# A change to a kernel

A Trainium2 kernel in Tile for eight cores. Each change is traced through the code before it is run; then its result is given, and at the end why.

## The inputs

From the reference program:

~~~python
kernel_name = 'mk_seq_postln_d1_jaxref_r8_3d1f8f'
~~~

The reference program's inputs, by name, type and shape, before any split over the cores:

~~~text
L0_attn_x: bfloat16 [16, 256, 128]
L0_attn_u_w: bfloat16 [128, 384]
L0_attn_u_b: bfloat16 [384]
L0_attn_v_w: bfloat16 [128, 384]
L0_attn_v_b: bfloat16 [384]
L0_attn_o_w: bfloat16 [384, 128]
L0_attn_o_b: bfloat16 [128]
L0_attn_pos_w: bfloat16 [1, 64]
L0_attn_pos_b: bfloat16 [64]
L0_attn_lw0: bfloat16 [64, 64]
L0_attn_lb0: bfloat16 [64]
L0_attn_lw1: bfloat16 [64, 64]
L0_attn_lb1: bfloat16 [64]
L0_attn_lw2: bfloat16 [64, 64]
L0_attn_lb2: bfloat16 [64]
L0_attn_out_w: bfloat16 [64, 384]
L0_attn_out_b: bfloat16 [384]
L0_ffn_slot_query: bfloat16 [1, 16, 128]
L0_ffn_d_Wq: bfloat16 [128, 128]
L0_ffn_d_Wk: bfloat16 [128, 128]
L0_ffn_d_Wv: bfloat16 [128, 128]
L0_ffn_d_Wo: bfloat16 [128, 128]
L0_ffn_d_bq: bfloat16 [128]
L0_ffn_d_bk: bfloat16 [128]
L0_ffn_d_bv: bfloat16 [128]
L0_ffn_d_bo: bfloat16 [128]
L0_ffn_c_Wq: bfloat16 [128, 128]
L0_ffn_c_Wk: bfloat16 [128, 128]
L0_ffn_c_Wv: bfloat16 [128, 128]
L0_ffn_c_Wo: bfloat16 [128, 128]
L0_ffn_c_bq: bfloat16 [128]
L0_ffn_c_bk: bfloat16 [128]
L0_ffn_c_bv: bfloat16 [128]
L0_ffn_c_bo: bfloat16 [128]
L0_ffn_e_ln_g: bfloat16 [16, 128]
L0_ffn_e_ln_b: bfloat16 [16, 128]
L0_ffn_e_W1: bfloat16 [16, 128, 512]
L0_ffn_e_b1: bfloat16 [16, 512]
L0_ffn_e_Wg: bfloat16 [16, 128, 512]
L0_ffn_e_bg: bfloat16 [16, 512]
L0_ffn_e_W2: bfloat16 [16, 512, 128]
L0_ffn_e_b2: bfloat16 [16, 128]
~~~

## The kernel

This version passes the check below.

~~~python
import contextlib
import numpy as np
import ml_dtypes
from concourse import mybir
from concourse.libnrt import PhysicalAddress, get_dma_mask_from_physical, logical_to_physical_core_id
BF = mybir.dt.bfloat16
H16 = mybir.dt.float16
F32 = mybir.dt.float32
ACTF = mybir.ActivationFunctionType
ALU = mybir.AluOpType
AX = mybir.AxisListType
def input_shard_spec():
    every = ("core_a", "core_b", "hbm")
    spec = {"L0_attn_x": (every, None, None)}
    for n in ("W1", "Wg", "W2"):
        spec["L0_ffn_e_" + n] = (every, None, None)
    for n in ("ln_g", "ln_b", "b1", "bg", "b2"):
        spec["L0_ffn_e_" + n] = (every, None)
    return spec
def _tables():
    p = np.arange(128)
    tt = np.arange(2)
    n = 2 * p[:, None] + tt[None, :]
    f = np.arange(256)
    th = 2 * np.pi * (f + 0.5) / 512.0
    ang = n[:, :, None] * th[None, None, :]
    fwd = np.concatenate([np.cos(ang), np.sin(ang)], axis=2) / 16
    tcol = (2 * p[None, :] + tt[:, None]).reshape(-1)
    fi = (np.arange(2)[None, :] * 128 + p[:, None])
    ang2 = th[fi][:, :, None] * tcol[None, None, :]
    c2, s2 = np.cos(ang2), np.sin(ang2)
    inv = np.stack([c2, -c2, s2], axis=2)
    ident = np.eye(128)
    cen = ident - 1.0 / 128
    ones = np.ones((128, 128))
    hq = p[:, None, None] // 16 + 8 * np.arange(2)[None, :, None]
    mask_hc = (np.arange(128)[None, None, :] // 8 == hq).astype(float)
    sel = (p[:, None] % 16 == np.arange(16)[None, :]).astype(float)
    mask_ch = (p[:, None] // 8 == np.arange(16)[None, :]).astype(float)
    blk = np.zeros((128, 256))
    blk[:16] = (np.arange(256)[None, :] // 16 == np.arange(16)[:, None])
    misc = np.concatenate([cen, -ident, ones, mask_hc.reshape(128, 256), sel, mask_ch, blk], axis=1)
    g = 0.99 ** n
    gn = np.concatenate([g, 8 * g], axis=1).astype(np.float32)
    h = lambda a: np.ascontiguousarray(a.astype(np.float16))
    return h(fwd.reshape(128, -1)), h(inv.reshape(128, -1)), h(ident), h(misc), gn
def kernel(tc, ins, outs):
    nc = tc.nc
    full = lambda v: v[tuple(slice(None) for _ in v.shape)]
    A = {k[len("L0_attn_"):]: full(v) for k, v in ins.items() if k.startswith("L0_attn_")}
    E = {k[len("L0_ffn_"):]: full(v) for k, v in ins.items() if k.startswith("L0_ffn_")}
    out = outs[0]
    t_fwd, t_inv, t_id, t_misc, t_gn = _tables()
    d_fwd = nc.inline_tensor(t_fwd, name="tab_fwd")
    d_inv = nc.inline_tensor(t_inv, name="tab_inv")
    d_id = nc.inline_tensor(t_id, name="tab_id")
    d_misc = nc.inline_tensor(t_misc, name="tab_misc")
    d_gn = nc.inline_tensor(t_gn, name="tab_gn")
    G = [list(range(8))]
    mm = nc.tensor.matmul
    V, S, P = nc.vector, nc.scalar, nc.gpsimd
    with (
        tc.sbuf_pool(name="const", bufs=1) as cp,
        tc.sbuf_pool(name="work", bufs=1) as wp,
        tc.psum_pool(name="psum", bufs=8) as pp,
    ):
        def ps(shape, dt=F32):
            return pp.tile(shape, dt, name="ps", tag="ps")
        def sb(name, shape, dt=H16):
            return wp.tile(shape, dt, name=name)
        SP, AC, PO = nc.sync, nc.scalar, nc.gpsimd
        def load(eng, name, shape, src, dt=BF, **kw):
            t = cp.tile(shape, dt, name=name)
            eng.dma_start(out=t[:], in_=src, **kw)
            return t
        col = lambda ap: ap.unsqueeze(1)
        row = lambda ap: ap.unsqueeze(0)
        recv1 = sb("recv1", [128, 8, 4])
        recvk = [sb(f"recvk{b}", [128, 8, 2]) for b in range(2)]
        recv2 = sb("recv2", [128, 8, 4])
        ev = [sb(f"ev{b}", [128, 8, 256], BF) for b in range(2)]
        wbc = load(SP, "wbc", [128, 64], A["pos_w"][0, :].partition_broadcast(128))
        bbc = load(SP, "bbc", [128, 64], A["pos_b"].partition_broadcast(128))
        tn = sb("tn", [128, 2], F32)
        PO.iota(tn[:], [[1, 2]], base=0, channel_multiplier=2, allow_small_or_imprecise_dtypes=True)
        identh = load(SP, "identh", [128, 128], d_id[:, :], H16)
        lw, lb = [None] * 3, [None] * 3
        lw[0] = load(SP, "lw0", [64, 64], A["lw0"])
        lb[0] = load(SP, "lb0", [128, 64], A["lb0"].partition_broadcast(128))
        xt = load(SP, "xt", [128, 2, 256], A["x"].rearrange("b (p q) d -> p b (q d)", q=2))
        lw[1] = load(PO, "lw1", [64, 64], A["lw1"])
        lb[1] = load(PO, "lb1", [128, 64], A["lb1"].partition_broadcast(128))
        S.preload_act_table_set("silu_and_others")
        zt = sb("zt", [128, 512], BF)
        V.memset(zt[:], 0.0)
        vb = cp.tile([128, 384], BF, name="vb")
        V.memset(vb[:], 0.0)
        SP.dma_start(out=vb[0:1, :], in_=row(A["v_b"]))
        vw = load(SP, "vw", [128, 384], A["v_w"])
        e0 = sb("e0", [128, 128], BF)
        V.memset(e0[:], 0.0)
        V.memset(e0[0:1, :], 1.0)
        lw[2] = load(SP, "lw2", [64, 64], A["lw2"])
        lb[2] = load(SP, "lb2", [128, 64], A["lb2"].partition_broadcast(128))
        ow = load(SP, "ow", [128, 3, 128], A["o_w"].rearrange("(t p) d -> p t d", p=128))
        fwd = load(SP, "fwd", [128, 2, 512], d_fwd[:, :].rearrange("p (t f) -> p t f", t=2), H16)
        gn = load(SP, "gn", [128, 4], d_gn[:, :], F32)
        half = sb("half", [128, 1], F32)
        V.memset(half[:], 0.5)
        epst = sb("epst", [128, 1], F32)
        V.memset(epst[:], 1e-5)
        ones16 = sb("ones16", [1, 16])
        V.memset(ones16[:], 1.0)
        va = []
        for b in range(2):
            va.append(sb(f"va{b}", [128, 2, 132]))
            V.memset(va[b][:, :, 128:132], 1.0)
        uw = load(SP, "uw", [128, 384], A["u_w"])
        ub = load(SP, "ub", [128, 3], A["u_b"].rearrange("(t p) -> p t", p=128), allow_slow_non_contiguous=True)
        ob = load(SP, "ob", [128, 1], col(A["o_b"]), allow_slow_non_contiguous=True)
        w65 = cp.tile([65, 384], BF, name="w65")
        SP.dma_start(out=w65[0:64, :], in_=A["out_w"])
        SP.dma_start(out=w65[64:65, :], in_=row(A["out_b"]))
        inv = load(SP, "inv", [128, 2, 3, 256], d_inv[:, :].rearrange("p (a b t) -> p a b t", a=2, b=3), H16)
        sq = load(SP, "sq", [16, 128], E["slot_query"].rearrange("o s d -> (o s) d"))
        W = {n: load(SP, n, [128, 128], E[n]) for n in ("d_Wq", "d_Wk")}
        dbq = load(SP, "dbq", [128, 1], col(E["d_bq"]), allow_slow_non_contiguous=True)
        misc = load(SP, "misc", [128, t_misc.shape[1]], d_misc[:, :], H16)
        o = 0
        def cut(w):
            nonlocal o
            o += w
            return misc[:, o - w:o]
        cen, nident, ones, mask_hc, sel, mask_ch, blk = [cut(w) for w in (128, 128, 128, 256, 16, 16, 256)]
        mask_hc = mask_hc.rearrange("p (t c) -> p t c", t=2)
        W["d_Wv"] = load(SP, "d_Wv", [128, 128], E["d_Wv"])
        wo2 = cp.tile([128, 2, 128], BF, name="wo2")
        SP.dma_start(out=wo2[:, 0], in_=E["d_Wo"])
        SP.dma_start(out=wo2[:, 1], in_=E["c_Wo"])
        dbv = load(SP, "dbv", [128, 1], col(E["d_bv"]), allow_slow_non_contiguous=True)
        dbo = load(SP, "dbo", [128, 1], col(E["d_bo"]), allow_slow_non_contiguous=True)
        for n in ("c_Wq", "c_Wk", "c_Wv"):
            W[n] = load(SP, n, [128, 128], E[n])
        cbq = load(SP, "cbq", [128, 1], col(E["c_bq"]), allow_slow_non_contiguous=True)
        cbv = load(SP, "cbv", [128, 1], col(E["c_bv"]), allow_slow_non_contiguous=True)
        cbo = load(SP, "cbo", [128, 1], col(E["c_bo"]), allow_slow_non_contiguous=True)
        lng = load(SP, "lng", [128, 2], E["e_ln_g"].rearrange("e d -> d e"), allow_slow_non_contiguous=True)
        lnb = load(SP, "lnb", [128, 2], E["e_ln_b"].rearrange("e d -> d e"), allow_slow_non_contiguous=True)
        w1g = cp.tile([128, 2, 2, 512], BF, name="w1g")
        SP.dma_start(out=w1g[:, :, 0], in_=E["e_W1"].rearrange("e d f -> d e f"))
        SP.dma_start(out=w1g[:, :, 1], in_=E["e_Wg"].rearrange("e d f -> d e f"))
        b1g = cp.tile([16, 128], BF, name="b1g")
        SP.dma_start(out=b1g[0:8, :], in_=E["e_b1"].rearrange("e (t p) -> (e t) p", p=128))
        SP.dma_start(out=b1g[8:16, :], in_=E["e_bg"].rearrange("e (t p) -> (e t) p", p=128))
        w2 = load(SP, "w2", [128, 2, 4, 128], E["e_W2"].rearrange("e (t p) d -> p e t d", p=128))
        eb2 = load(SP, "eb2", [1, 256], row(E["e_b2"].rearrange("e d -> (e d)")))
        eb2c = load(SP, "eb2c", [128, 2], E["e_b2"].rearrange("e d -> d e"), allow_slow_non_contiguous=True)
        ET = mybir.EngineType
        with contextlib.ExitStack() as stack:
            cc = stack.enter_context(tc.collective(
                replica_groups=G, shared_outs=[recv1[:], recvk[0][:], recvk[1][:], recv2[:], ev[0][:], ev[1][:]], sems=8))
            manual = stack.enter_context(contextlib.ExitStack())
            manual.enter_context(tc.manual_schedule(engines={ET.Activation, ET.PE, ET.DVE, ET.Pool}))
            T = nc.tensor.transpose
            hs = [sb(f"h{i}", [128, 2, 64]) for i in range(4)]
            ss = [[sb(f"ss{i}{t}", [128, 1], F32) for t in range(2)] for i in range(4)]
            rt = [[sb(f"rt{i}{t}", [128, 1], F32) for t in range(2)] for i in range(4)]
            iv = [[sb(f"iv{i}{t}", [128, 1], F32) for t in range(2)] for i in range(4)]
            rT = [[sb(f"rT{i}{t}", [64, 128]) for t in range(2)] for i in range(3)]
            junk = sb("junk", [128, 64])
            xT = sb("xT", [128, 512], BF)
            v = sb("v", [128, 4, 384])
            uT = sb("uT", [128, 3, 512])
            vsp = sb("vsp", [128, 2, 2, 2, 384])
            identb = sb("identb", [128, 128], BF)
            hp, pn = {}, {}
            def m_ss(i, t):
                V.tensor_tensor_reduce(junk[:], hs[i][:, t], hs[i][:, t], 1.0, 0.0, ALU.mult, ALU.add, ss[i][t][:])
                P.tensor_tensor(rt[i][t][:], ss[i][t][:], half[:], ALU.pow)
            def m_tr(i, t):
                hp[i, t] = ps([64, 128], H16)
                T(hp[i, t][:], hs[i][:, t], identh[:])
            def m_relu(i, t):
                V.tensor_scalar(rT[i][t][:], hp[i, t][:], 0.0, 8.0, ALU.max, ALU.mult)
            def m_mm(i, t):
                pn[i, t] = ps([128, 64])
                mm(pn[i, t][:], rT[i][t][:], lw[i][:], start=True, stop=True)
            def m_add(i, t):
                V.tensor_scalar(rt[i][t][:], rt[i][t][:], 8e-8, None, ALU.add)
            def m_inv(i, t):
                V.reciprocal(iv[i][t][:], rt[i][t][:])
            def m_next(i, t):
                V.scalar_tensor_tensor(hs[i + 1][:, t], pn[i, t][:], iv[i][t][:], lb[i][:], ALU.mult, ALU.add)
            def emit_xT(b):
                xp = ps([128, 256], BF)
                for t in range(2):
                    T(xp[:, t * 128:(t + 1) * 128], xt[:, b, t * 128:(t + 1) * 128], identb[:])
                S.copy(xT[:, b * 256:(b + 1) * 256], xp[:])
            pvs = {}
            def v_bias(j):
                pvs[j] = ps([128, 384])
                mm(pvs[j][:], e0[:], vb[:], start=True, stop=False)
            def emit_v(j):
                mm(pvs[j][:], xT[:, j * 128:(j + 1) * 128], vw[:], start=False, stop=True)
                S.activation(v[:, j, :], pvs[j][:], ACTF.Silu)
            pus = {}
            def u_mm(ct):
                pus[ct] = ps([128, 512])
                mm(pus[ct][:], uw[:, ct * 128:(ct + 1) * 128], xT[:], start=True, stop=True)
            def u_act(ct):
                S.activation(uT[:, ct, :], pus[ct][:], ACTF.Silu, bias=ub[:, ct:ct + 1])
            pfv = {}
            def vsp_mm(b, ft, k):
                pfv[b, ft, k] = pf = ps([128, 384])
                for t in range(2):
                    mm(pf[:], fwd[:, t, k * 256 + ft * 128:k * 256 + ft * 128 + 128], v[:, b * 2 + t, :],
                       start=(t == 0), stop=(t == 1))
            def vsp_copy(b, ft, k):
                S.copy(vsp[:, b, ft, k, :], pfv[b, ft, k][:])
            def emit_vsp(b, ft, k):
                vsp_mm(b, ft, k)
                vsp_copy(b, ft, k)
            def warm(n):
                pd = ps([128, 512])
                for _ in range(n):
                    mm(pd[:, 0:256], zt[:, 0:128], zt[:, 0:256], start=True, stop=True)
            owc = sb("owc", [128, 3, 128])
            csum = sb("csum", [128, 5], F32)
            cjunk = sb("cjunk", [128, 128])
            xTb = sb("xTb", [128, 512])
            def center_sum(src, c):
                S.activation(cjunk[:], src, ACTF.Identity, scale=-1.0 / 128, accum_out=csum[:, c:c + 1])
            def center(dst, src, c):
                center_sum(src, c)
                P.tensor_scalar(dst, src, csum[:, c:c + 1], None, ALU.add)
            warm(11)
            for t in range(2):
                V.scalar_tensor_tensor(hs[0][:, t], wbc[:], tn[:, t:t + 1], bbc[:], ALU.mult, ALU.add)
            S.copy(identb[:], identh[:])
            for t in range(2):
                m_ss(0, t)
                m_tr(0, t)
            warm(2)
            m_relu(0, 0)
            m_mm(0, 0)
            fill = [
                (lambda: (emit_xT(0), v_bias(0)), lambda: (emit_xT(1), emit_v(0), v_bias(1))),
                (lambda: (emit_v(1), center_sum(ow[:, 0], 0), v_bias(2)), lambda: (emit_v(2), center_sum(ow[:, 1], 1), v_bias(3))),
                (lambda: (emit_v(3), u_mm(0), center_sum(ow[:, 2], 2)), lambda: emit_vsp(0, 0, 0)),
            ]
            for i in range(3):
                m_add(i, 0)
                m_relu(i, 1)
                m_mm(i, 1)
                m_inv(i, 0)
                m_next(i, 0)
                if i == 0:
                    warm(2)
                if i < 2:
                    m_tr(i + 1, 0)
                fill[i][0]()
                m_add(i, 1)
                m_ss(i + 1, 0)
                m_inv(i, 1)
                if i < 2:
                    m_relu(i + 1, 0)
                    m_mm(i + 1, 0)
                m_next(i, 1)
                if i < 2:
                    m_tr(i + 1, 1)
                m_ss(i + 1, 1)
                fill[i][1]()
            sqT = sb("sqT", [128, 16])
            wkT = sb("wkT", [128, 128], BF)
            qs = sb("qs", [128, 16])
            qblk = sb("qblk", [128, 16, 16])
            qt = sb("qt", [128, 256])
            oc0, zc0 = sb("oc0", [128, 16]), sb("zc0", [128, 16])
            dbqs, cbqs = sb("dbqs", [128, 1], F32), sb("cbqs", [128, 1], F32)
            ccol = sb("ccol", [128, 1], F32)
            w1s = sb("w1s", [128, 2, 2, 512])
            def prep_slots_a():
                P.tensor_scalar(dbqs[:], dbq[:], 8 ** -0.5, None, ALU.mult)
                psq = ps([128, 16])
                mm(psq[:], sq[:], identh[0:16, 0:16], start=True, stop=True)
                S.copy(sqT[:], psq[:])
                pk = ps([128, 128], BF)
                T(pk[:], W["d_Wk"][:], identb[:])
                S.copy(wkT[:], pk[:])
            def prep_slots_b():
                pq = ps([128, 16])
                mm(pq[:], W["d_Wq"][:], sqT[:], start=True, stop=True)
                S.activation(qs[:], pq[:], ACTF.Identity, bias=dbqs[:], scale=8 ** -0.5)
            def prep_slots_q():
                P.tensor_tensor(qblk[:], qs[:].unsqueeze(1).to_broadcast([128, 16, 16]),
                                mask_ch.unsqueeze(2).to_broadcast([128, 16, 16]), ALU.mult)
            def prep_slots_c():
                pqt = ps([128, 256])
                mm(pqt[:], wkT[:], qblk[:].rearrange("c h q -> c (h q)"), start=True, stop=True)
                S.copy(qt[:], pqt[:])
            def prep_o_a():
                pc0 = ps([128, 16])
                mm(pc0[:], sq[:], identh[0:16, 0:16], start=True, stop=False)
                mm(pc0[:], wo2[:, 0], dbv[:].to_broadcast([128, 16]), start=False, stop=True)
                S.activation(oc0[:], pc0[:], ACTF.Identity, bias=dbo[:])
            def prep_col():
                pcc = ps([128, 1])
                mm(pcc[:], wo2[:, 1], cbv[:], start=True, stop=True)
                S.activation(ccol[:], pcc[:], ACTF.Identity, bias=cbo[:])
            def prep_o_b():
                pc1 = ps([128, 16])
                mm(pc1[:], cen, oc0[:], start=True, stop=True)
                S.copy(zc0[:], pc1[:])
            g65 = sb("g65", [128, 2, 65])
            h3r = sb("h3r", [128, 2, 64])
            V.tensor_copy(g65[:, :, 64:65], gn[:, 0:2].unsqueeze(2))
            V.tensor_scalar(h3r[:], hs[3][:], 0.0, None, ALU.max)
            emit_vsp(0, 0, 1)
            u_act(0)
            emit_vsp(0, 1, 0)
            emit_vsp(0, 1, 1)
            for t in range(2):
                m_add(3, t)
                m_inv(3, t)
                V.tensor_scalar(g65[:, t, 0:64], h3r[:, t], iv[3][t][:], gn[:, 2 + t:3 + t], ALU.mult, ALU.mult)
            asp = sb("asp", [128, 2, 2, 384])
            gf = sb("gf", [65, 512])
            vsp_mm(1, 0, 0)
            for c in range(3):
                P.tensor_scalar(owc[:, c], ow[:, c], csum[:, c:c + 1], None, ALU.add)
            for k in range(2):
                gp = ps([65, 256])
                for t in range(2):
                    mm(gp[:], g65[:, t, :], fwd[:, t, k * 256:(k + 1) * 256], start=(t == 0), stop=(t == 1))
                (V.tensor_copy if k == 0 else S.copy)(gf[:, k * 256:(k + 1) * 256], gp[:])
            vsp_copy(1, 0, 0)
            V.tensor_scalar(xTb[:], xT[:], ob[:], None, ALU.add)
            vsp_mm(1, 0, 1)
            for ft in range(2):
                for k in range(2):
                    pa = ps([128, 384])
                    mm(pa[:], gf[:, k * 256 + ft * 128:k * 256 + (ft + 1) * 128], w65[:], start=True, stop=True)
                    if (ft, k) != (0, 0):
                        S.copy(asp[:, ft, k, :], pa[:])
                    else:
                        V.tensor_copy(asp[:, ft, k, :], pa[:])
            prod = sb("prod", [128, 2, 2, 4, 384])
            psum1 = sb("psum1", [128, 2, 2, 384])
            gated = sb("gated", [128, 3, 512])
            woc = sb("woc", [128, 2, 128])
            x1T = sb("x1T", [128, 512])
            qT = sb("qT", [128, 512])
            def emit_prod(b, ft):
                for k in range(2):
                    V.tensor_tensor(prod[:, b, ft, 2 * k:2 * k + 2], vsp[:, b, ft],
                                    asp[:, ft, k].unsqueeze(1).to_broadcast([128, 2, 384]), ALU.mult)
            def emit_sum(ft):
                P.tensor_tensor(psum1[:, ft, 0], prod[:, 1, ft, 0], prod[:, 1, ft, 3], ALU.subtract)
                V.tensor_tensor(psum1[:, ft, 1], prod[:, 1, ft, 1], prod[:, 1, ft, 2], ALU.add)
            pinv = {}
            def inv0(ct, ft):
                if ft == 0:
                    pinv[0, ct] = ps([128, 256])
                for i, k in enumerate((0, 2, 2, 1)):
                    mm(pinv[0, ct][:], prod[:, 0, ft, i, ct * 128:(ct + 1) * 128], inv[:, ft, k, :],
                       start=(ft == 0 and i == 0), stop=(ft == 1 and i == 3))
            def inv1(ct, ft):
                if ft == 0:
                    pinv[1, ct] = ps([128, 256])
                for i in range(2):
                    mm(pinv[1, ct][:], psum1[:, ft, i, ct * 128:(ct + 1) * 128], inv[:, ft, 2 * i, :],
                       start=(ft == 0 and i == 0), stop=(ft == 1 and i == 1))
            def emit_gate(b, ct):
                V.tensor_tensor(gated[:, ct, b * 256:(b + 1) * 256], pinv[b, ct][:], uT[:, ct, b * 256:(b + 1) * 256], ALU.mult)
            def rstd(dst, var, scale=1.0):
                S.activation(dst, var, ACTF.Ln, bias=epst[:], scale=scale)
                S.activation(dst, dst, ACTF.Exp, scale=-0.5)
            def centred_var(po, nm):
                var = sb("var" + nm, [128, 2], F32)
                sqj = sb("sqj" + nm, [128, 2, 128], BF)
                for t in range(2):
                    S.activation(sqj[:, t], po[t][:], ACTF.Square, scale=128 ** -0.5, accum_out=var[:, t:t + 1])
                return var
            pos, zs, rx, pxT = {}, {}, {}, {}
            def ln1_mm(b):
                pos[b] = po = [ps([128, 128]) for t in range(2)]
                for t in range(2):
                    sl = slice((b * 2 + t) * 128, (b * 2 + t + 1) * 128)
                    mm(po[t][:], xTb[:, sl], cen, start=True, stop=False)
                    for ct in range(3):
                        mm(po[t][:], gated[:, ct, sl], owc[:, ct, :], start=False, stop=(ct == 2))
            def ln1_stat(b):
                zs[b] = sb(f"zs{b}", [128, 2, 128])
                var = centred_var(pos[b], f"x{b}")
                rx[b] = sb(f"rx{b}", [128, 2], F32)
                S.copy(zs[b][:, 0], pos[b][0][:])
                S.activation(rx[b][:], var[:], ACTF.Ln, bias=epst[:])
                S.copy(zs[b][:, 1], pos[b][1][:])
                S.activation(rx[b][:], rx[b][:], ACTF.Exp, scale=-0.5)
            dgr = {}
            def ln1_dgr(b):
                dgr[b] = sb(f"dgr{b}", [128, 2, 128])
                V.tensor_scalar(dgr[b][:, 0], identh[:], rx[b][:, 0:1], None, ALU.mult)
                if b:
                    S.activation(dgr[b][:, 1], identh[:], ACTF.Copy, scale=rx[b][:, 1:2])
                else:
                    V.tensor_scalar(dgr[b][:, 1], identh[:], rx[b][:, 1:2], None, ALU.mult)
            def ln1_tr(b):
                pxT[b] = ps([128, 2, 128])
                for t in range(2):
                    mm(pxT[b][:, t], zs[b][:, t], dgr[b][:, t], start=(t == 0), stop=(t == 1))
            def ln1_out(b):
                (S.copy if b else V.tensor_copy)(x1T[:, b * 256:(b + 1) * 256], pxT[b][:].rearrange("d t n -> d (t n)"))
            vsp_copy(1, 0, 1)
            emit_prod(0, 0)
            emit_vsp(1, 1, 0)
            emit_vsp(1, 1, 1)
            prep_slots_a()
            u_mm(1)
            u_act(1)
            emit_prod(0, 1)
            emit_prod(1, 0)
            inv0(0, 0)
            inv0(1, 0)
            inv0(2, 0)
            emit_sum(0)
            prep_slots_b()
            u_mm(2)
            u_act(2)
            S.preload_act_table_set("natural_log_exp_and_others")
            emit_prod(1, 1)
            emit_sum(1)
            prep_slots_q()
            for c in range(2):
                center(woc[:, c], wo2[:, c], 3 + c)
            for ct in range(3):
                inv0(ct, 1)
                emit_gate(0, ct)
            for ct in range(3):
                inv1(ct, 0)
            inv1(0, 1)
            emit_gate(1, 0)
            inv1(1, 1)
            prep_slots_c()
            ln1_mm(0)
            ln1_stat(0)
            inv1(2, 1)
            for ct in range(1, 3):
                emit_gate(1, ct)
            ln1_dgr(0)
            w2T = [sb(f"w2T{e}", [128, 512], BF) for e in range(2)]
            wk2 = [sb(f"wk2{e}", [128, 4, 128]) for e in range(2)]
            pw = {}
            def prep_w2T(e):
                pw[e] = ps([128, 512], BF)
                for t in range(4):
                    T(pw[e][:, t * 128:(t + 1) * 128], w2[:, e, t, :], identb[:])
            def prep_w2c(e):
                S.copy(w2T[e][:], pw[e][:])
            def prep_wk2(e):
                pk = ps([128, 4, 128])
                for t in range(4):
                    mm(pk[:, t, :], w2T[e][:, t * 128:(t + 1) * 128], W["c_Wk"][:], start=(t == 0), stop=(t == 3))
                (V.tensor_copy if e else S.copy)(wk2[e][:], pk[:])
            mask_chs = sb("mask_chs", [128, 16, 16])
            P.tensor_scalar(cbqs[:], cbq[:], 8 ** -0.5, None, ALU.mult)
            P.tensor_copy(mask_chs[:], mask_ch.unsqueeze(2).to_broadcast([128, 16, 16]))
            P.tensor_scalar(w1s[:, 0].rearrange("p m f -> p (m f)"), w1g[:, 0].rearrange("p m f -> p (m f)"),
                            lng[:, 0:1], None, ALU.mult)
            ln1_mm(1)
            ln1_tr(0)
            prep_w2T(0)
            ln1_out(0)
            ln1_stat(1)
            ln1_dgr(1)
            aT = sb("aT", [128, 16, 2])
            psc, dmx, pst, pTs, dg, py, yms = {}, {}, {}, {}, {}, {}, {}
            def sa_scores(b):
                bs = slice(b * 256, (b + 1) * 256)
                psc[b] = ps([128, 2, 256])
                for t in range(2):
                    mm(psc[b][:, t, :], qt[:, t * 128:(t + 1) * 128], x1T[:, bs], start=(t == 0), stop=(t == 1))
            def sa_scoresT(b):
                pst[b] = ps([128, 2, 256])
                for t in range(2):
                    mm(pst[b][:, t, :], x1T[:, b * 256 + t * 128:b * 256 + (t + 1) * 128], qt[:], start=(t == 0), stop=False)
            def sa_v(b):
                pv2 = ps([128, 2, 128])
                for t in range(2):
                    mm(pv2[:, t, :], x1T[:, b * 256 + t * 128:b * 256 + (t + 1) * 128], W["d_Wv"][:], start=(t == 0), stop=(t == 1))
                S.copy(va[b][:, :, 0:128], pv2[:])
            def sa_max(b):
                mx = sb(f"dmx{b}", [128, 2], F32)
                V.tensor_reduce(mx[:], psc[b][:], AX.X, ALU.max)
                dmx[b] = mx
            def sa_exp(b):
                dg = sb(f"dg{b}", [128, 2, 128], BF)
                for t in range(2):
                    V.tensor_scalar(dg[:, t, :], nident, dmx[b][:, t:t + 1], None, ALU.mult)
                for g in range(2):
                    for t in range(2):
                        mm(pst[b][:, t, g * 128:(g + 1) * 128], ones, dg[:, g, :], start=False, stop=(t == 1 and g == 1))
                for g in range(2):
                    pTs[b, g] = sb(f"pT{b}{g}", [128, 2, 128])
                    S.activation(pTs[b, g][:], pst[b][:, :, g * 128:(g + 1) * 128], ACTF.Exp)
            def sa_pv(b):
                for g in range(2):
                    py[b, g] = ps([128, 132])
                    for t in range(2):
                        mm(py[b, g][:, 0:129], pTs[b, g][:, t], va[b][:, t, 0:129], start=(t == 0), stop=(t == 1))
            def sa_out(b):
                rc = sb(f"rc{b}", [128, 2], F32)
                ym = sb(f"ym{b}", [128, 2, 128])
                selr = sb(f"selr{b}", [128, 2, 16])
                for g in range(2):
                    V.reciprocal(rc[:, g:g + 1], py[b, g][:, 128:129])
                    V.tensor_tensor(ym[:, g], py[b, g][:, 0:128], mask_hc[:, g], ALU.mult)
                    V.tensor_tensor(selr[:, g], sel, rc[:, g:g + 1].to_broadcast([128, 16]), ALU.mult)
                yms[b] = ym, selr
            def sa_a(b):
                ym, selr = yms[b]
                pat = ps([128, 16])
                for g in range(2):
                    mm(pat[:], ym[:, g, :], selr[:, g, :], start=(g == 0), stop=(g == 1))
                (V.tensor_copy if b else S.copy)(aT[:, :, b], pat[:])
            def emit_q(b):
                pq2 = ps([128, 256])
                mm(pq2[:], W["c_Wq"][:], x1T[:, b * 256:(b + 1) * 256], start=True, stop=True)
                V.tensor_scalar(qT[:, b * 256:(b + 1) * 256], pq2[:], 8 ** -0.5, cbqs[:], ALU.mult, ALU.add)
            sa_scores(0)
            prep_o_a()
            ln1_tr(1)
            sa_max(0)
            ln1_out(1)
            sa_v(0)
            prep_w2c(0)
            sa_scoresT(0)
            sa_scores(1)
            sa_exp(0)
            sa_scoresT(1)
            sa_v(1)
            sa_max(1)
            warm(2)
            sa_pv(0)
            sa_exp(1)
            sa_out(0)
            prep_wk2(0)
            sa_pv(1)
            prep_w2T(1)
            sa_a(0)
            prep_o_b()
            prep_w2c(1)
            prep_col()
            sa_out(1)
            warm(3)
            sa_a(1)
            warm(1)
            V.tensor_scalar(w1s[:, 1].rearrange("p m f -> p (m f)"), w1g[:, 1].rearrange("p m f -> p (m f)"),
                            lng[:, 1:2], None, ALU.mult)
            aTf = aT[:].rearrange("c q b -> c (q b)")
            pz0 = ps([128, 32])
            mm(pz0[:], identh[:], zc0[:].unsqueeze(2).to_broadcast([128, 16, 2]), start=True, stop=False)
            mm(pz0[:], woc[:, 0], aTf, start=False, stop=True)
            zsq = sb("zsq", [128, 32], BF)
            S.activation(zsq[:], pz0[:], ACTF.Square)
            pss = ps([128, 32])
            prep_wk2(1)
            mm(pss[:], ones, zsq[:], start=True, stop=True)
            ro = sb("ro", [128, 32], F32)
            rstd(ro[:], pss[:], 1.0 / 128)
            send1 = sb("send1", [128, 8, 4])
            V.tensor_tensor(send1[:].rearrange("d s k -> d (s k)"), pz0[:], ro[:], ALU.mult)
            inc = cc.remote_dma_broadcast_einops(
                recv1[:], send1[:], remote_sem=cc.sems[0], rearrange="R p S f -> S p R f")
            cc.wait_inc(cc.sems[0], inc, acquire=[recv1[:]])
            po = ps([128, 32])
            mm(po[:], identh[:], oc0[:].unsqueeze(2).to_broadcast([128, 16, 2]), start=True, stop=False)
            mm(po[:], wo2[:, 0], aTf, start=False, stop=True)
            oT = sb("oT", [128, 16, 2])
            V.tensor_copy(oT[:].rearrange("d q b -> d (q b)"), po[:])
            S.preload_act_table_set("silu_and_others")
            x1Tb = sb("x1Tb", [128, 512])
            V.tensor_scalar(x1Tb[:], x1T[:], ccol[:], None, ALU.add)
            pz, su, ug = [], [], []
            for e in range(2):
                pz.append(ps([128, 2, 4, 16]))
                bk = blk[0:16, :].rearrange("p (m e k) -> p m e k", m=2, e=2)[:, :, e, :]
                mm(pz[e][:].rearrange("p m t k -> p m (t k)"), b1g[:], bk, start=True, stop=False)
                for m in range(2):
                    for t in range(4):
                        mm(pz[e][:, m, t, :], w1g[:, e, m, t * 128:(t + 1) * 128], lnb[:, e:e + 1].to_broadcast([128, 16]), start=False, stop=False)
            emit_q(0)
            emit_q(1)
            pkk = ps([128, 32])
            mm(pkk[:], W["c_Wk"][:], oT[:].rearrange("d q b -> d (q b)"), start=True, stop=True)
            warm(2)
            kbf, kbo, psm, mx, mxb, vk, pso, pes, pnd, pfs, ao, ys = ({} for _ in range(12))
            def ta_kb(dst, src, b):
                kb = sb(f"kb{dst is kbf}{b}", [128, 16, 16])
                V.tensor_tensor(kb[:], src.unsqueeze(1).to_broadcast([128, 16, 16]), mask_chs[:], ALU.mult)
                dst[b] = kb[:].rearrange("c h s -> c (h s)")
            for e in range(2):
                for m in range(2):
                    for t in range(4):
                        mm(pz[e][:, m, t, :], w1s[:, e, m, t * 128:(t + 1) * 128], recv1[:, :, e * 2:(e + 1) * 2], start=False, stop=((m, t) == (1, 3)))
                su.append(sb(f"su{e}", [128, 2, 64]))
                S.activation(su[e][:].rearrange("p m k -> p (m k)"), pz[e][:].rearrange("p m t k -> p (m t k)"), ACTF.Silu)
                ug.append(sb(f"ug{e}", [128, 4, 16]))
                V.tensor_tensor(ug[e][:].rearrange("p t k -> p (t k)"), su[e][:, 0, :], su[e][:, 1, :], ALU.mult)
            pyk = ps([128, 2, 16])
            for e in range(2):
                mm(pyk[:, e, :], W["c_Wk"][:], eb2c[:, e:e + 1].to_broadcast([128, 16]), start=(e == 0), stop=False)
            py = ps([128, 2, 16])
            for e in range(2):
                mm(py[:, e, :], eb2[:, e * 128:(e + 1) * 128], ones16[:], start=(e == 0), stop=False)
            pkkv = pkk[:].rearrange("c (q b) -> c q b", b=2)
            ta_kb(kbo, pkkv[:, :, 0], 0)
            warm(2)
            def experts_out(p, wt):
                for e in range(2):
                    for t in range(4):
                        mm(p[:, e, :], wt(e, t), ug[e][:, t, :], start=False, stop=(e == 1 and t == 3))
            def send(snd, r, k):
                inc = cc.remote_dma_broadcast_einops(
                    r[:], snd, remote_sem=cc.sems[k], rearrange="R p S f -> S p R f")
                cc.wait_inc(cc.sems[k], inc, acquire=[r[:]])
            experts_out(pyk, lambda e, t: wk2[e][:, t, :])
            sendk = sb("sendk", [128, 2, 8, 2])
            V.tensor_copy(sendk[:].rearrange("d b r e -> d e r b"), pyk[:].rearrange("d e (r b) -> d e r b", b=2))
            for b in range(2):
                send(sendk[:, b], recvk[b], 1 + b)
            experts_out(py, lambda e, t: w2[:, e, t, :])
            send2 = sb("send2", [128, 8, 2, 2])
            V.tensor_copy(send2[:].rearrange("d r e b -> d e r b"), py[:].rearrange("d e (r b) -> d e r b", b=2))
            send(send2[:].rearrange("d s e b -> d s (e b)"), recv2, 3)
            S.preload_act_table_set("natural_log_exp_and_others")
            y2 = recv2[:].rearrange("d r (e b) -> d (r e) b", b=2)
            tiles = [(b, t) for b in range(2) for t in range(2)]
            tsl = lambda b, t: slice(b * 256 + t * 128, b * 256 + (t + 1) * 128)
            pvv = {}
            def ta_scores(b, t, k, first):
                if first:
                    if b == 0 or t == 0:
                        psm[b] = ps([128, 2, 256])
                    psm[b, t] = psm[b][:, t]
                mm(psm[b, t], qT[:, tsl(b, t)], k[b], start=(first and (b == 0 or t == 0)), stop=(not first and (b == 0 or t == 1)))
            def ta_scoresT(b, t, k, first):
                if first:
                    pso[b, t] = ps([128, 2, 128])
                for g in range(2):
                    mm(pso[b, t][:, g, :], k[b][:, g * 128:(g + 1) * 128], qT[:, tsl(b, t)], start=(first and g == 0), stop=False)
            def ta_max(b, t):
                mx[b, t] = sb(f"cmx{b}{t}", [128, 16], BF)
                V.tensor_reduce(mx[b, t][:], psm[b, t].rearrange("p (h s) -> p h s", s=16), AX.X, ALU.max)
            def ta_spread(copy, b, t):
                mxb[b, t] = sb(f"cmxb{b}{t}", [128, 256], BF)
                copy(mxb[b, t][:].rearrange("p (h s) -> p h s", s=16), mx[b, t][:].unsqueeze(2).to_broadcast([128, 16, 16]))
            def ta_exp(b, t):
                for g in range(2):
                    mm(pso[b, t][:, g, :], mxb[b, t][:, g * 128:(g + 1) * 128], nident, start=False, stop=(g == 1))
                pes[b, t] = sb(f"pe{b}{t}", [128, 2, 128])
                S.activation(pes[b, t][:], pso[b, t][:], ACTF.Exp)
            def ta_v(b):
                o2r = sb(f"o2r{b}", [128, 8, 16])
                P.tensor_tensor(o2r[:], oT[:, :, b].unsqueeze(1).to_broadcast([128, 8, 16]),
                                y2[:, :, b].unsqueeze(1).to_broadcast([128, 8, 16]), ALU.add)
                pvv[b] = ps([128, 128])
                mm(pvv[b][:], o2r[:].rearrange("d r s -> d (r s)"), W["c_Wv"][:], start=True, stop=True)
            def ta_vk(b):
                vk[b] = sb(f"vk{b}", [128, 2, 128])
                V.tensor_tensor(vk[b][:], pvv[b][:].unsqueeze(1).to_broadcast([128, 2, 128]), mask_hc, ALU.mult)
            def ta_pv(b, t):
                pnd[b, t] = ps([128, 2, 128])
                for g in range(2):
                    mm(pnd[b, t][:, 1, :], mask_hc[:, g, :], pes[b, t][:, g, :], start=(g == 0), stop=False)
                for g in range(2):
                    mm(pnd[b, t][:, 0, :], vk[b][:, g, :], pes[b, t][:, g, :], start=False, stop=(g == 1))
            rd = sb("rd", [128, 4, 128], F32)
            def ta_ln(b, t):
                S.activation(rd[:, b * 2 + t], pnd[b, t][:, 1, :], ACTF.Ln)
            def ta_rcp(b, t):
                S.activation(rd[:, b * 2 + t], rd[:, b * 2 + t], ACTF.Exp, scale=-1.0)
            def ta_ao(b, t):
                ao[b, t] = sb(f"ao{b}{t}", [128, 128])
                V.tensor_tensor(ao[b, t][:], pnd[b, t][:, 0, :], rd[:, b * 2 + t], ALU.mult)
            def ta_base(b, t):
                pfs[b, t] = ps([128, 128])
                mm(pfs[b, t][:], x1Tb[:, tsl(b, t)], cen, start=True, stop=False)
            def ta_out(b, t):
                mm(pfs[b, t][:], ao[b, t][:], woc[:, 1], start=False, stop=True)
            yvar = sb("yvar", [128, 2, 2, 2], F32)
            yst = sb("yst", [128, 2, 2, 6], F32)
            ry = [sb(f"ry{b}", [128, 2], F32) for b in range(2)]
            def ta_bn(b, t):
                V.bn_stats(yst[:, b, t], pfs[b, t][:])
            def ta_ag(b, t):
                V.bn_aggr(yvar[:, b, t], yst[:, b, t])
            def ta_var(b, t, eng):
                if eng is S:
                    sqj = sb(f"sqjy{b}{t}", [128, 128], BF)
                    S.activation(sqj[:], pfs[b, t][:], ACTF.Square, scale=128 ** -0.5, accum_out=yvar[:, b, t, 1:2])
                else:
                    V.bn_stats(yst[:, b, t], pfs[b, t][:])
                    V.bn_aggr(yvar[:, b, t], yst[:, b, t])
            def ta_rln2(b):
                S.activation(ry[b][:], yvar[:, b, :, 1], ACTF.Ln, bias=epst[:])
            def ta_rexp2(b):
                S.activation(ry[b][:], ry[b][:], ACTF.Exp, scale=-0.5)
            def ta_rln(b, t):
                S.activation(ry[b][:, t:t + 1], yvar[:, b, t, 1:2], ACTF.Ln, bias=epst[:])
            def ta_rexp(b, t):
                S.activation(ry[b][:, t:t + 1], ry[b][:, t:t + 1], ACTF.Exp, scale=-0.5)
            def ta_y(b, t, eng):
                ys[b, t] = y = sb(f"y{b}{t}", [128, 128], BF)
                if eng is S:
                    S.activation(y[:], pfs[b, t][:], ACTF.Copy, scale=ry[b][:, t:t + 1])
                else:
                    V.tensor_scalar(y[:], pfs[b, t][:], ry[b][:, t:t + 1], None, ALU.mult)
            for t in range(2):
                ta_scores(0, t, kbo, True)
            for t in range(2):
                ta_scoresT(0, t, kbo, True)
            ta_kb(kbo, pkkv[:, :, 1], 1)
            for t in range(2):
                ta_scores(1, t, kbo, True)
            for t in range(2):
                ta_scoresT(1, t, kbo, True)
            for b in range(2):
                ta_kb(kbf, recvk[b][:].rearrange("d r e -> d (r e)"), b)
            for b in range(2):
                for t in range(2):
                    ta_scores(b, t, kbf, False)
                if b == 0:
                    for t in range(2):
                        ta_scoresT(0, t, kbf, False)
            ta_max(0, 0)
            ta_max(0, 1)
            ta_max(1, 0)
            ta_v(0)
            ta_vk(0)
            ta_spread(S.copy, 0, 0)
            ta_spread(S.copy, 0, 1)
            ta_v(1)
            for t in range(2):
                ta_scoresT(1, t, kbf, False)
            ta_spread(V.tensor_copy, 1, 0)
            ta_max(1, 1)
            ta_exp(0, 0)
            ta_exp(0, 1)
            ta_spread(V.tensor_copy, 1, 1)
            ta_vk(1)
            ta_exp(1, 0)
            ta_pv(0, 0)
            ta_ln(0, 0)
            ta_pv(0, 1)
            ta_ln(0, 1)
            ta_rcp(0, 0)
            ta_base(0, 0)
            ta_pv(1, 0)
            ta_rcp(0, 1)
            ta_exp(1, 1)
            ta_ao(0, 0)
            ta_base(0, 1)
            ta_out(0, 0)
            ta_ln(1, 0)
            ta_ao(0, 1)
            ta_out(0, 1)
            ta_pv(1, 1)
            ta_bn(0, 0)
            ta_base(1, 0)
            ta_base(1, 1)
            ta_rcp(1, 0)
            ta_bn(0, 1)
            ta_ag(0, 0)
            ta_ln(1, 1)
            ta_ag(0, 1)
            ta_ao(1, 0)
            ta_out(1, 0)
            ta_rln(0, 0)
            ta_rcp(1, 1)
            ta_rexp(0, 0)
            ta_rln(0, 1)
            ta_ao(1, 1)
            ta_out(1, 1)
            ta_y(0, 0, V)
            ta_rexp(0, 1)
            ta_var(1, 0, S)
            ta_y(0, 1, V)
            ta_rln(1, 0)
            ta_var(1, 1, V)
            ta_rexp(1, 0)
            ta_rln(1, 1)
            ta_y(1, 0, V)
            ta_rexp(1, 1)
            ta_y(1, 1, S)
            manual.close()
            rows = out.rearrange("(r b) (p q) d -> b p r (q d)", b=2, q=2)
            for arm in tc.SwitchCoreId([ET.Pool, ET.SP], n=128):
                rank = arm.logical % 8
                phys = [logical_to_physical_core_id(arm.logical - rank + r, 0) for r in range(8)]
                masks = [get_dma_mask_from_physical(p, phys[0]) for p in phys]
                to = PhysicalAddress.from_phys(phys[0])
                for b, t in tiles:
                    cc.remote_dma(
                        ev[b][:, rank, t * 128:(t + 1) * 128], ys[b, t][:], remote_sem=cc.sems[4 + b * 2 + rank // 4],
                        pid=to.pnc, routing_id=to.rid, dma_engine_mask=masks[rank])
                for b in range(2):
                    for die in range(2):
                        rs = slice(die * 4, die * 4 + 4)
                        if rank == 0:
                            cc.wait_inc(cc.sems[4 + b * 2 + die], 2 * sum(bin(m).count("1") for m in masks[rs]),
                                        acquire=[ev[b][:, rs, :]])
                            nc.sync.dma_start(out=rows[b, :, rs], in_=ev[b][:, rs, :])
~~~

## The check

Each version is built for the chip and then run in the instruction-level simulator with its race detector on. The run must end, and the outputs must be finite and agree with the reference within bounds. A version can fail by a data race, a semaphore race, a deadlock, NaN or inf, wrong values, a read of memory that it has not written, or a refusal by the build. The simulator fills memory that was never written with NaN and refuses most reads of bytes that still belong to an earlier tile. Tile gives a tile its slot at its first write; tiles of one tag take their slots in the order in which the code first writes them, while other ready work may be reordered; a deadlock over slots is found when the kernel is built.

## Change 1, to the kernel above

~~~diff
--- before.py
+++ after.py
@@ -658,6 +658,8 @@
             def ta_exp(b, t):
                 for g in range(2):
                     mm(pso[b, t][:, g, :], mxb[b, t][:, g * 128:(g + 1) * 128], nident, start=False, stop=(g == 1))
+                ta_expa(b, t)
+            def ta_expa(b, t):
                 pes[b, t] = sb(f"pe{b}{t}", [128, 2, 128])
                 S.activation(pes[b, t][:], pso[b, t][:], ACTF.Exp)
             def ta_v(b):
@@ -680,6 +682,10 @@
                 S.activation(rd[:, b * 2 + t], pnd[b, t][:, 1, :], ACTF.Ln)
             def ta_rcp(b, t):
                 S.activation(rd[:, b * 2 + t], rd[:, b * 2 + t], ACTF.Exp, scale=-1.0)
+            den = sb("den", [128, 128], F32)
+            def ta_den(b, t):
+                V.tensor_copy(den[:], pnd[b, t][:, 1, :])
+                P.tensor_scalar(rd[:, b * 2 + t], den[:], -1.0, None, ALU.pow)
             def ta_ao(b, t):
                 ao[b, t] = sb(f"ao{b}{t}", [128, 128])
                 V.tensor_tensor(ao[b, t][:], pnd[b, t][:, 0, :], rd[:, b * 2 + t], ALU.mult)
@@ -749,45 +755,45 @@
             ta_exp(0, 1)
             ta_spread(V.tensor_copy, 1, 1)
             ta_vk(1)
-            ta_exp(1, 0)
             ta_pv(0, 0)
             ta_ln(0, 0)
+            ta_rcp(0, 0)
+            for g in range(2):
+                mm(pso[1, 0][:, g, :], mxb[1, 0][:, g * 128:(g + 1) * 128], nident, start=False, stop=(g == 1))
             ta_pv(0, 1)
             ta_ln(0, 1)
-            ta_rcp(0, 0)
+            ta_expa(1, 0)
             ta_base(0, 0)
-            ta_pv(1, 0)
             ta_rcp(0, 1)
             ta_exp(1, 1)
             ta_ao(0, 0)
             ta_base(0, 1)
             ta_out(0, 0)
-            ta_ln(1, 0)
+            ta_pv(1, 0)
             ta_ao(0, 1)
             ta_out(0, 1)
+            ta_den(1, 0)
             ta_pv(1, 1)
-            ta_bn(0, 0)
             ta_base(1, 0)
             ta_base(1, 1)
-            ta_rcp(1, 0)
+            ta_var(0, 0, S)
+            ta_rln(0, 0)
             ta_bn(0, 1)
-            ta_ag(0, 0)
+            ta_rexp(0, 0)
+            ta_ag(0, 1)
+            ta_y(0, 0, V)
             ta_ln(1, 1)
-            ta_ag(0, 1)
+            ta_rln(0, 1)
             ta_ao(1, 0)
             ta_out(1, 0)
-            ta_rln(0, 0)
             ta_rcp(1, 1)
-            ta_rexp(0, 0)
-            ta_rln(0, 1)
+            ta_rexp(0, 1)
             ta_ao(1, 1)
             ta_out(1, 1)
-            ta_y(0, 0, V)
-            ta_rexp(0, 1)
+            ta_y(0, 1, V)
             ta_var(1, 0, S)
-            ta_y(0, 1, V)
             ta_rln(1, 0)
-            ta_var(1, 1, V)
+            ta_var(1, 1, S)
             ta_rexp(1, 0)
             ta_rln(1, 1)
             ta_y(1, 0, V)
~~~

### Trace

1. The diff by hunk.
   - Hunk 1 splits `ta_exp` into the max matmuls plus `ta_expa`, which allocates `pe{b}{t}` and runs the Exp. It touches `pso`, `pes`.
   - Hunk 2 adds the SBUF tile `den` [128,128] F32 and `ta_den`: a DVE copy of `pnd[b, t][:, 1, :]` to `den`, then a Pool pow of -1 into `rd[:, b * 2 + t]`.
   - Hunk 3 reorders the tail. The two matmuls of `ta_exp(1, 0)` move after `ta_rcp(0, 0)` and its Exp after `ta_ln(0, 1)`. `ta_pv(1, 0)` moves behind `ta_out(0, 0)`. `ta_ln(1, 0)` and `ta_rcp(1, 0)` give way to `ta_den(1, 0)`. `ta_bn(0, 0)` and `ta_ag(0, 0)` give way to `ta_var(0, 0, S)`. `ta_var(1, 1, V)` becomes S. The rln, rexp and y calls are shuffled. No semaphore is named.

2. Hunk 1: are all names bound? `ta_expa` is defined right after `ta_exp` in the same function body, and both are called only later. For (0,0), (0,1), (1,1), `ta_exp` emits the same instructions as before. For (1,0) the loose loop emits `mm(pso[1, 0][:, g, :], mxb[1, 0]..., nident, start=False, stop=(g == 1))`, equal to the body with b=1, t=0. The loop rebinds `g` at kernel level; the helpers bind their own `g` in loops of their own, so none sees it.

3. Is `mxb[1, 0]` written before that read? `ta_spread(V.tensor_copy, 1, 0)` stands above it and reads `mx[1, 0]` from `ta_max(1, 0)`. The group in `pso[1, 0]` was opened by `ta_scoresT(1, 0, kbo, True)` with start at g=0, then continued with kbf. Could a matmul put in between clear its bits? `first_mm` clears, per the Trainium skill on PSUM, only the 2 KiB bank holding the output. `pnd[0, 0]`, opened in between, is another tile in another bank, since PSUM tiles are padded to a bank and two live tiles do not share one. The partial sum survives.

4. PSUM slots, tag `ps`, 8 of them, counted from `psm[0, 0]` by first write: `psm[0, 0]` 0, `psm[0, 1]` 1 (`ta_scores` makes a tile for each), `pso[0,0]` 2, `pso[0,1]` 3, `psm[1]` 4, `pso[1,0]` 5, `pso[1,1]` 6, `pvv[0]` 7, and `pvv[1]` on 0 again, free after `ta_max(0, 0)`. The second lap, begun by `pvv[1]`, goes on in the new order: `pnd[0,0]`, `pnd[0,1]`, `pfs[0,0]`, `pfs[0,1]`, `pnd[1,0]`, `pnd[1,1]`, `pfs[1,0]`; `pfs[1,1]` begins a third. Taken as a ring, which tile must be released for each?
   - `pnd[0,0]` takes 1, free after `ta_max(0, 1)`.
   - `pnd[0,1]` takes 2, free after the Exp of (0,0).
   - `pfs[0,0]` takes 3, free after the Exp of (0,1).
   - `pfs[0,1]` takes 4, free after `ta_max(1, 1)`.
   - `pnd[1,0]` takes 5, free after `ta_expa(1, 0)`.
   - `pnd[1,1]` takes 6, free after the Exp of (1,1).
   - `pfs[1,0]` and `pfs[1,1]` take 7 and 0, free after `ta_vk(0)` and `ta_vk(1)`.

   Each releasing reader is emitted before the write that needs it. With a free pool in place of a ring, a released slot is available at the same points. The third lap has one tile, `pfs[1,1]`, which takes the slot of `pvv[1]`.

5. Can the fixed engine orders form a cycle?
   - PE: pv00, max matmuls 10, pv01, base00, max matmuls 11, base01, out00, pv10, out01, pv11, base10, base11, out10, out11.
   - ACT: ln00, rcp00, ln01, expa10, rcp01, exp11, var00, rln00, rexp00, ln11, rln01, rcp11, rexp01, var10, rln10, var11, rexp10, rln11, rexp11, y11.
   - DVE: spread11, vk1, ao00, ao01, den copy, bn01, ag01, y00, ao10, ao11, y01, y10.
   - Pool: the two adds of `ta_v`, then the pow.

   Edges: out00 needs ao00, which needs rcp00, which needs only pv00. The den copy needs pv10, behind out00 on PE, and ao00 precedes it on DVE. bn01 needs out01, hence ao01, which is ahead of the den copy. y00 needs rexp00, whose chain is var00 from out00. ao10 needs the pow, which needs the den copy. ao11 needs rcp11; ahead of that on ACT sits rln01, which needs ag01, already ahead of ao11. Every edge points to an earlier emitted instruction, so the order of emission is itself a valid schedule.

6. Hunk 2 operands. DVE may read PSUM; the copy goes fp32 PSUM to fp32 SBUF. GpSimd cannot touch PSUM, as the Trainium skill says; is the pow given any? `P.tensor_scalar(rd[:, b * 2 + t], den[:], -1.0, None, ALU.pow)` has `den` and `rd`, both from `wp`, an SBUF pool. The call form with `None` matches `P.tensor_scalar(dst, src, csum[:, c:c + 1], None, ALU.add)`, and Pool pow appears in `m_ss` as a tensor_tensor. Whether Pool takes pow with an immediate in tensor_scalar is not stated by the Trainium skill; this remains a small open risk.

7. Is the value right? `pnd[1, 0][:, 1, :]` sums exp(score − max) over a head's slots. It is positive and about 1 or more, as the maximum's term is near 1, so the power -1 is finite and equals exp(−ln x) of the old path. `ta_ao(1, 0)` reads `rd[:, 2]`, [128,128], written whole by Pool. ACT writes `rd[:, 0]`, `rd[:, 1]`, `rd[:, 3]`: disjoint bytes. No writer of `rd[:, 2]` is missing after ln and rcp of (1,0) go.

8. Ordering around `den`: DVE writes, Pool reads, on different queues. Tile adds the semaphore from the RAW edge; manual order fixes sequence and leaves tracked dependencies standing. `den` is used once, so no WAR arises. The copy may hold the shared port pair against Pool, which costs time only.

9. Removed `ta_bn(0, 0)`/`ta_ag(0, 0)`: who writes `yvar[:, 0, 0, 1:2]`? `ta_var(0, 0, S)` through `accum_out`, before `ta_rln(0, 0)`. The sum of squares at scale 128^-0.5 is the variance only with zero mean. `pfs` is `x1Tb` times `cen` plus `ao` times `woc[:, 1]`, and `woc` came through `center`, so every row has mean near zero. The same holds for (1,1). The Ln read of the accumulator follows on ACT itself, a same-engine read after write, which the tracked dependency covers.

10. Remaining reads in the shuffle. `ta_ag(0, 1)` follows `ta_bn(0, 1)`. `ta_y(0, 0, V)` follows `ta_rexp(0, 0)`, `ta_y(0, 1, V)` follows `ta_rexp(0, 1)`, `ta_y(1, 0, V)` follows `ta_rexp(1, 0)`. While DVE reads `ry[0][:, 0:1]`, ACT writes only `ry[0][:, 1:2]`. All four `ys` are made before the remote DMAs.

11. PSUM bank conflicts: `pnd[1, 0]` is now read by DVE alone. `pfs[0, 0]` is read by ACT for the square, then by DVE for y, which depends on rexp00. `pfs[1, 1]` is read only by ACT. `pnd[1, 1]` has ACT's ln, then DVE's ao behind rcp11. No pair overlaps.

12. Space and names: `den` adds 512 B per partition, `sqjy00` and `sqjy11` 256 B each; the names are new. Square was already used beside Ln and Exp here, so the tables are not a new matter.

13. Weighing. No fault was found. The riskiest new access is Pool's pow into `rd[:, 2]`, read by `ta_ao(1, 0)`; `ta_den(1, 0)` emitted ahead of it, with SBUF operands, closes it. The residual doubt is acceptance of immediate pow on Pool. The forecast is a pass.

Verdict before the run: it passes the check (chance of passing: 90 in 100).

### Result

The version was refused by the build.

~~~text
AssertionError: tensor_scalar on nc.gpsimd: op0=pow and op1=bypass must each be one of bypass, add, subtract, mult, max, min, is_equal, is_gt, is_ge, is_le, is_lt, the Pool engine's TENSOR_SCALAR op set (neuron-cc: NCC_IXCG966 "Instruction engine check failed (Pool)"; a bit-vector op pair is a Vector-engine-only form there, NCC_IBIR766). not_equal and the bit-vector ops run on nc.vector.tensor_scalar; divide, pow, mod and abs_max on neither engine's tensor_scalar
~~~

## Trying a fix

Step 6 left this open. The refused `op0=pow` is the `ALU.pow` of `ta_den`, the only Pool tensor_scalar with pow; the others use add or mult. The repair can supply -1 as a tensor: `m_ss` builds with Pool tensor_tensor pow, so Pool keeps the work.

~~~diff
--- before.py
+++ after.py
@@ -108,4 +108,6 @@
         half = sb("half", [128, 1], F32)
         V.memset(half[:], 0.5)
+        neg1 = sb("neg1", [128, 1], F32)
+        V.memset(neg1[:], -1.0)
         epst = sb("epst", [128, 1], F32)
         V.memset(epst[:], 1e-5)
@@ -686,5 +688,5 @@
             def ta_den(b, t):
                 V.tensor_copy(den[:], pnd[b, t][:, 1, :])
-                P.tensor_scalar(rd[:, b * 2 + t], den[:], -1.0, None, ALU.pow)
+                P.tensor_tensor(rd[:, b * 2 + t], den[:], neg1[:].to_broadcast([128, 128]), ALU.pow)
             def ta_ao(b, t):
                 ao[b, t] = sb(f"ao{b}{t}", [128, 128])
~~~

The build has already taken a Pool tensor_tensor pow in `m_ss`, and Pool operands spread by `to_broadcast` in `prep_slots_q`. The pair is new, but every operand is fp32 in SBUF. `neg1` is written once, early, so no order changes, and it adds one small tile. What remains is a second fault in the reordered tail hidden by the refusal; the releasing readers of step 4 and the engine orders of step 5 hold, so a pass is likely. Chance of passing: 88 in 100.

The patched version passed the check.

The run confirms that the Pool pow builds as a `tensor_tensor` with `neg1` broadcast along the free dimension, and that the reordered tail passes this check; the patched version was not run on a chip. The patch cures the fault and keeps the Pool power and the reordering. It gives up only the immediate, for one small tile and one memset. No run tested a hunk alone.

## Why change 1 failed

The rule comes from the message: a `tensor_scalar` on `nc.gpsimd` takes its two operations from a fixed set without pow. Bypass, the `op1` in the message, is allowed. Pow is missing from the Vector engine's `tensor_scalar` too, so moving the line to `V` would not help. Before the change, each Pool `tensor_scalar` stayed inside the set, and the one Pool pow, in `m_ss`, used the other form.

On a chip. The build refuses this version, so no program exists and nothing reaches a chip.

The trace in hindsight. Step 6 went wrong in how it weighed its evidence. It paired two half precedents: the `None` call form of an `ALU.add` `tensor_scalar`, and the pow of a `tensor_tensor` in `m_ss`. Neither shows `tensor_scalar` with pow on Pool. The step named that gap, then called it a small risk, and step 13 let it fall to a pass.

The printed code held a hint: to raise to 0.5, `m_ss` uses a `half` tile filled by `V.memset(half[:], 0.5)` and a `tensor_tensor`, while every earlier Pool `tensor_scalar` has only add or mult. That pointed at a limit on the form without proving it; the set itself is only in the message.

Step 8 has a slip that does not touch the verdict. It says that the `den` copy may hold the shared port pair against Pool, but that copy reads PSUM, and the Trainium skill's page on VectorE limits the two-port modes to a source and a destination both in SBUF. The releasing readers of step 4 and the engine orders of step 5 hold. The patched version keeps the reordering and shows no second fault under this check.

To carry over. When a change adds a `tensor_scalar` on `nc.gpsimd`, check its op0 and op1 against the Pool engine's set for that instruction; pow used there in a `tensor_tensor` is no evidence for `tensor_scalar`.
